# A change to a kernel

A Trainium2 kernel in raw Bass. Each change is traced through the code before it is run; then its result is given, and at the end why.

## The inputs

The reference program's inputs, by name, type and shape:

~~~text
L0_attn_x: float32 [4, 1024, 256]
L0_attn_qkv_w: float32 [256, 768]
L0_attn_qkv_b: float32 [768]
L0_attn_rq_w: float32 [256, 64]
L0_attn_rq_b: float32 [64]
L0_attn_rkv_w: float32 [256, 128]
L0_attn_rkv_b: float32 [128]
L0_attn_rout_w: float32 [64, 256]
L0_attn_rout_b: float32 [256]
L0_attn_out_w: float32 [256, 256]
L0_attn_out_b: float32 [256]
L0_attn_gl_w: float32 [16, 1]
L0_attn_gr_w: float32 [16, 1]
L0_ffn_attn_mask: bool [1024, 1024]
L0_ffn_Wg: float32 [256, 16]
L0_ffn_Wq: float32 [16, 256, 64]
L0_ffn_bq: float32 [16, 64]
L0_ffn_Wkv: float32 [16, 256, 128]
L0_ffn_bkv: float32 [16, 128]
L0_ffn_Wo: float32 [16, 64, 256]
L0_ffn_bo: float32 [256]
L0_ffn_ln_g: float32 [256]
L0_ffn_ln_b: float32 [256]
L0_c: float32 [4, 256]
L0_wmod: float32 [256, 1536]
~~~

## The kernel

This version passes the check below. Parts that the changes do not touch are left out, as marked.

~~~python
from contextlib import ExitStack
import concourse.bass as bass
from concourse import mybir
F32 = mybir.dt.float32
BF16 = mybir.dt.bfloat16
ALU = mybir.AluOpType
ACT = mybir.ActivationFunctionType
AX_X = mybir.AxisListType.X
B, S, D = 4, 1024, 256
P = 128
KC = D // P
H, HD = 16, 16
NB = S // P
NT = B * NB
LH, LT, LD = 4, 64, 64
CH = S // LT
CPB = P // CH
VC = HD + 2
NTERM = 6
KS = NTERM * HD
NP = H // 2
NG = H // 4
RING = 4
QG = P // 4
WIN = P + QG
S_HEADS = ((0, 3), (3, 6), (6, 9), (9, 12), (12, 14), (14, 16))
NS = len(S_HEADS)
LAST_ST, LAST_PV, LAST_MAX = 6, 0, 4
EPS = 1e-5
BIG = -1.0e9
RUNS = ((0, 3), (1, 2), (2, 1))
NRUN = len(RUNS)
LEAD = 4
BASE = 6
Y_BASE = 3
SU_SILU, SU_MODT, SU_ROWS = 3, 9, 22
SU_PRE = SU_ROWS + 17
SU_ALL = SU_PRE + B // 2
SP_LOADED, SP_ZERO, SP_SCALED = 4, 10, 14
SP_ALL = SP_SCALED + B // 2
SA_EXP, SA_QK = 1, 3
C_ID, C_SM, C_SM0, C_RV = 0, P, P + 2 * QG, P + 2 * QG + P
C_RV1 = C_RV + 2 * LD
C_IND = C_RV1 + LD
C_BRK = C_IND + P
C_BD = C_BRK + 1
LTX = LT + S // CH - CPB
C_END = C_BD + LH * LTX
R_V, R_RV = 0, D
R_G, R_B, R_O = R_RV + LD, R_RV + LD + D, R_RV + LD + 2 * D
R_GL, R_GR = R_O + D, R_O + D + HD
R_END = R_GR + HD
def build(nc, x, qk_b, sel, qkv_w, rq_w, rq_b, rkv_w, rk_b, rout_w, rout_b, out_w, c_t, wmod, rows, consts, out):
    ctx = ExitStack()
    with ctx:
        def sb(name, shape, dt=F32):
            return ctx.enter_context(nc.sbuf_tensor(name, shape, dt))
        def bank(name):
            return ctx.enter_context(nc.psum_tensor(name, [P, 512], F32))
        started = {"PE": [], "DVE": [], "ACT": [], "POOL": []}
        def sem(name):
            return ctx.enter_context(nc.semaphore(name))
        def counted(name, engine):
            s = sem(name)
            started[engine].append((s, BASE))
            return s
# ... lines 67 to 79 left out
        brq = sb("brq", [LD, 1])
# ... lines 81 to 95 left out
        half = sb("half", [P, 1])
# ... lines 97 to 99 left out
        bqk = sb("bqk", [P, 2, KC])
        qkf = sb("qkf", [P, 2, KC, 2 * P])
# ... lines 102 to 105 left out
        rqT = sb("rqT", [P, 2, P])
# ... lines 107 to 143 left out
        p_a, p_qkv, p_misc = bank("p_a"), bank("p_qkv"), bank("p_misc")
# ... lines 145 to 149 left out
        mod_rows = nc.dram_tensor("mod_rows", (6, B, D), F32, kind="Internal").ap()
        scr = [nc.dram_tensor(f"scr_{c}", (3, P, KC * 2 * P), BF16, kind="Internal").ap() for c in "qk"]
        loaded_c, loaded_m, loaded_m2 = sem("loaded_c"), sem("loaded_m"), sem("loaded_m2")
        loaded_k, loaded_bd, loaded_w = sem("loaded_k"), sem("loaded_bd"), sem("loaded_w")
        rows_stored, loaded_g, loaded_t = sem("rows_stored"), sem("loaded_g"), sem("loaded_t")
        loaded_q, loaded_x0, loaded_x = sem("loaded_q"), sem("loaded_x0"), sem("loaded_x")
        loaded_x1 = sem("loaded_x1")
        y_stored = [sem("y_stored0"), sem("y_stored1")]
        loaded_b, loaded_1 = sem("loaded_b"), sem("loaded_1")
        terms_stored = [sem("q_terms_stored"), sem("k_terms_stored")]
        stack_loaded = [sem("q_stack_loaded"), sem("k_stack_loaded")]
        su_dve, su_act, su_pe, su_pool = sem("setup_dve"), sem("setup_act"), sem("setup_pe"), sem("setup_pool")
        st1_ready, mv1_ready, ve1_ready = (counted(n, "DVE") for n in ("st1_ready", "mv1_ready", "ve1_ready"))
        rstd1_ready = counted("rstd1_ready", "POOL")
        xn_ready = counted("xn_ready", "DVE")
        hT_psum, hT_ready = counted("hT_psum", "PE"), counted("hT_ready", "ACT")
        pooled_ready = counted("pooled_ready", "DVE")
        qk_psum, qk_copied = counted("qk_psum", "PE"), counted("qk_copied", "DVE")
        v_psum, v_copied = counted("v_psum", "PE"), counted("v_copied", "DVE")
        rqT_ready = counted("rqT_ready", "DVE")
        lat_psum, lat_copied, rvb_ready, bvd_ready = (counted("lat_psum", "PE"), counted("lat_copied", "DVE"),
                                                      counted("rvb_ready", "DVE"), counted("bvd_ready", "DVE"))
        part1_ready, res_ready = counted("part1_ready", "ACT"), counted("res_ready", "POOL")
        part2_ready, part3_ready = counted("part2_ready", "ACT"), counted("part3_ready", "POOL")
        s_psum = [counted(f"s_psum{i}", "PE") for i in range(NS)]
        s_max = [counted(f"s_max{i}", "DVE") for i in range(NS)]
        mT_psum, shift_ready = counted("mT_psum", "PE"), counted("shift_ready", "ACT")
        st_psum = [counted(f"st_psum{i}", "PE") for i in range(NP)]
        exp_done = [counted(f"exp_done{i}", "ACT") for i in range(NP)]
        masked = [counted(f"masked{g}", "POOL") for g in range(NG)]
        pv_psum = [counted(f"pv_psum{g}", "PE") for g in range(NG)]
        ls_psum, lmx_ready, lexp_ready = counted("ls_psum", "PE"), counted("lmx_ready", "DVE"), counted("lexp_ready", "ACT")
        rden_ready = counted("rden_ready", "DVE")
        lpT_psum, lpT_ready = counted("lpT_psum", "PE"), counted("lpT_ready", "ACT")
        loT_psum, loT_ready = counted("loT_psum", "PE"), counted("loT_ready", "DVE")
        rem_psum, rem_ready = counted("rem_psum", "PE"), counted("rem_ready", "ACT")
        oT_ready = counted("oT_ready", "ACT")
        o_psum = counted("o_psum", "PE")
        ssum_ready, srec_ready, local_ready = (counted(n, "DVE") for n in ("ssum_ready", "srec_ready", "local_ready"))
        th_ready = counted("th_ready", "ACT")
        tg_ready, mix_ready = (counted(n, "DVE") for n in ("tg_ready", "mix_ready"))
        dif_ready = counted("dif_ready", "POOL")
        mixT_psum, mixT_ready = counted("mixT_psum", "PE"), counted("mixT_ready", "ACT")
# ... lines 193 to 200 left out
        def done(t):
            return min(t, NT - 1) + 1 + BASE
        def x_of(t):
            return x_all[:, t * D:(t + 1) * D]
        def per_batch(tile, t, width=D):
            return tile[:, (t // NB) * width:(t // NB + 1) * width]
        def heads(ap, k=HD):
            return ap.rearrange("p (h k) -> p h k", k=k)
        def bc(ap, n):
            return ap.unsqueeze(2).to_broadcast([ap.shape[0], ap.shape[1], n])
        def seen(t):
            return LT // 2 if t % NB < NB // 2 else LT
        def values_of(t):
            return bvd[:, t % 2, :, :] if seen(t) == LT else bvd1[:, t % 2:t % 2 + 1, :]
        def by_head(ap, t):
            return ap[:, 0:LH * seen(t)].rearrange("p (h l) -> p h l", h=LH)
        def pair_of(t):
            return t - t % 2
        def halves(t, per):
            return per * (t // 2 + 1 + Y_BASE)
        def term(half, s):
            return terms[:, half, 2 - s if half else s, :, :]
        def q_of(t):
            return qst[:, t // 2 % 2, :, :].rearrange("p h (r n) -> p h r n", n=P)[:, :, t % 2, :]
        def scale_wo(eng, b, setup_sem):
            return eng.tensor_tensor(wo[:, b * KC * D:(b + 1) * KC * D].rearrange("p (k n) -> p k n", k=KC),
                                     wo_in.rearrange("p (k n) -> p k n", k=KC),
                                     ga[:, b * D:(b + 1) * D].unsqueeze(1).to_broadcast([P, KC, D]), ALU.mult)\
                      .then_inc(setup_sem, 1)
        block = ctx.enter_context(nc.Block())
        def stages_of(n):
            return "".join(c for c, t in zip("APQKSTCD", (n + LEAD, n + 3, n + 2, n + 1, n, n - 1, n - 2, n - 3)) if 0 <= t < NT)
        def run(slot):
            for n in range(NT + 3):
                slot(n, stages_of(n))
        def stored(t):
            return 16 * (t // 2 + 1 + Y_BASE)
        @block.sync
        def _(sp):
# ... lines 240 to 246 left out
            sp.dma_start(cst[:, 0:C_BD], consts[:, 0:C_BD]).then_inc(loaded_k, 16)
            sp.dma_start(bqk[:, :, :].rearrange("p j k -> p (j k)"), qk_b).then_inc(loaded_b, 16)
            sp.dma_start(row[:, :], rows.partition_broadcast(P)).then_inc(loaded_k, 16)
            sp.dma_start(x_all[:, 0:2 * D].rearrange("p (t d) -> p t d", d=D),
# ... lines 251 to 258 left out
            def store_rows():
                sp.wait_ge(su_dve, SU_ROWS)
                sp.dma_start(mod_rows.rearrange("j b d -> b j d"), mrow6[:, 0:6, :]).then_inc(rows_stored, 16)
                sp.wait_ge(rows_stored, 16)
                sp.dma_start(ga, mod_rows[0].rearrange("b d -> (b d)").partition_broadcast(P)).then_inc(loaded_g, 16)
                for j, tile in enumerate((obg, s1, c1, g3, b3)):
                    sp.dma_start(tile[:, :], mod_rows[1 + j].rearrange("b d -> (b d)").partition_broadcast(P))\
                      .then_inc(loaded_t, 16)
            def load_batch(b):
                if b > 1:
                    sp.wait_ge(su_dve, SU_ALL)
                    sp.wait_ge(su_pool, SP_ALL)
                sp.dma_start(x_all[:, b * NB * D:(b + 1) * NB * D].rearrange("p (t d) -> p t d", d=D),
                             x[b * NB:(b + 1) * NB].rearrange("t p d -> p t d")).then_inc(loaded_x, 16)
            def store_terms(r):
                half = r % 2
                sp.wait_ge(part3_ready, done(r))
                sp.wait_ge(stack_loaded[half], halves(r - 2, 16 * NRUN))
                sp.dma_start(scr[half].rearrange("t p n -> p t n"), terms[:, half, :, :, :].rearrange("p s b n -> p s (b n)"))\
                  .then_inc(terms_stored[half], 16)
# ... lines 279 to 296 left out
            def store(t):
                sp.wait_ge(y_ready, done(t))
                sp.dma_start(out[t],
                             y[:, t % 2, :]).then_inc(y_stored[t % 2], 16)
            def slot(t, stages):
                r, d = t + 2, t - 3
                Q, D_ = ("Q" in stages, "D" in stages)
                if Q:
                    store_terms(r)
                if Q and t % 2:
                    load_stack(r)
                if D_:
                    store(d)
                if Q and t % 2 == 0:
                    load_stack(r)
# ... lines 312 to 322 left out
        def _(pool):
            for s, v in started["POOL"]:
                pool.sem_inc(s, v)
            for t in (wrq, wrk, wro, mod_t):
                pool.memset(t[:], 0.0).then_inc(su_pool, 1)
            pool.memset(half[:, :], -0.5).then_inc(su_pool, 1)
            for t in (rqT, loT, bvd, pooled, mtok):
                pool.memset(t[:], 0.0).then_inc(su_pool, 1)
            def scale_weights():
                pool.wait_ge(loaded_w, 16 * 9)
                pool.tensor_scalar(wrq[:, :, :], wrq[:, :, :], (LD // LH) ** -0.5, None, ALU.mult).then_inc(su_pool, 1)
                pool.tensor_scalar(brq[:, :], brq[:, :], (LD // LH) ** -0.5, None, ALU.mult).then_inc(su_pool, 1)
                pool.tensor_scalar(wrk[:, :, :], wrk[:, :, :], 1.0 / CH, None, ALU.mult).then_inc(su_pool, 1)
                pool.tensor_scalar(wrv[:, :, :], wrv[:, :, :], 1.0 / CH, None, ALU.mult).then_inc(su_pool, 1)
            def res1(t):
                pool.wait_ge(part1_ready, done(t))
                half = t % 2
                pool.tensor_tensor(qkf[:, half, :, :], qkf[:, half, :, :], term(half, 0), ALU.subtract)\
                    .then_inc(res_ready, 1)
            def part3(t):
                pool.wait_ge(part2_ready, done(t))
                half = t % 2
                pool.tensor_tensor(term(half, 2), qkf[:, half, :, :], term(half, 1), ALU.subtract)\
                    .then_inc(part3_ready, 1)
            def mask(t, g):
                pool.wait_ge(exp_done[2 * g], done(t))
                pool.wait_ge(exp_done[2 * g + 1], done(t))
                own = pr[:, 4 * g:4 * g + 4, 1, :]
                ins = pool.affine_select(out=own, in_=own, compare_op=ALU.is_ge, fill=0.0, base=-1,
                                         pattern=[[0, 4], [1, P]], channel_multiplier=-1)
                if t % NB:
                    prev = pr[:, 4 * g:4 * g + 4, 0, :]
                    ins = pool.affine_select(out=prev, in_=prev, compare_op=ALU.is_ge, fill=0.0, base=-1,
                                             pattern=[[0, 4], [-P, P]], channel_multiplier=P + 1)
                ins.then_inc(masked[g], 1)
            def power(ve_, rstd_, s_ve, s_rstd, t):
                pool.wait_ge(s_ve, done(t))
                pool.tensor_tensor(rstd_[:, :], ve_[:, :], half[:, :], ALU.pow).then_inc(s_rstd, 1)
            def rstd1(t):
                pool.wait_ge(xn_ready, done(t - 1))
                power(ve1, rstd, ve1_ready, rstd1_ready, t)
            def rstd2_of(t):
                power(ve2, rstd2, ve2_ready, rstd2_ready, t)
            def rstd3_of(t):
                power(ve3, rstd3, ve3_ready, rstd3_ready, t)
            def difference(t):
                pool.wait_ge(local_ready, done(t))
                pool.wait_ge(rem_ready, done(t))
                pool.wait_ge(tg_ready, done(t - 1))
                pool.wait_ge(th_ready, done(t - 1))
                pool.tensor_tensor(dif[:, :, :], local[:, :, :], rem[:, t % RING, :, :], ALU.subtract).then_inc(dif_ready, 1)
            def add_bias(t):
                pool.wait_ge(x1_ready, done(t - 1))
                if t == 0:
                    pool.wait_ge(loaded_t, 16 * 5)
                elif t % NB == 0:
                    pool.wait_ge(loaded_x, 16 * (t // NB))
                pool.tensor_tensor(xb[:, :], x_of(t), per_batch(obg, t), ALU.add).then_inc(xb_ready, 1)
            def add_u(t):
                pool.wait_ge(x1_ready, done(t))
                pool.wait_ge(y_ready, done(t - 1))
                pool.tensor_tensor(ux[:, :], x1[:, t % 2, :], per_batch(b3, t), ALU.add).then_inc(ux_ready, 1)
            def slot(t, stages):
                a, r, m, c, d = t + LEAD, t + 2, t - 1, t - 2, t - 3
                A, Q, T, C, D = ("A" in stages, "Q" in stages, "T" in stages, "C" in stages, "D" in stages)
                if Q:
                    res1(r)
                if A:
                    rstd1(a)
                if Q:
                    part3(r)
                if D:
                    add_u(d)
                if C:
                    add_bias(c)
                    difference(c)
                if D:
                    rstd2_of(d)
                if T:
                    mask(m, 0)
                    mask(m, 1)
                    mask(m, 2)
                if D:
                    rstd3_of(d)
                if T:
                    mask(m, 3)
            pool.wait_ge(su_pool, SP_ZERO)
            pool.wait_ge(loaded_k, 32)
            b0, b1, b2, b3_ = 0, 1, 2, 3
# ... lines 412 to 425 left out
        def _(act):
# ... lines 427 to 429 left out
            act.wait_ge(loaded_c, 16)
            act.activation(cs[:, :, :], ct[:, :, :], ACT.Exp, scale=-1.0).then_inc(su_act, 1)
            act.wait_ge(su_pool, SP_LOADED)
            act.dma_start(wrq[:, :, 0:LD], rq_w.rearrange("(k p) n -> p k n", p=P)).then_inc(loaded_w, 16)
            act.dma_start(wrk[:, :, 0:LD], rkv_w[:, 0:LD].rearrange("(k p) n -> p k n", p=P)).then_inc(loaded_w, 16)
            act.dma_start(wrv[:, :, :], rkv_w[:, LD:2 * LD].rearrange("(k p) n -> p k n", p=P)).then_inc(loaded_w, 16)
            act.dma_start(wro[0:LD, :, 0:HD], rout_w.rearrange("p (h k) -> p h k", k=HD)).then_inc(loaded_w, 16)
            act.dma_start(wro[LD:LD + 1, :, 0:HD], rout_b.rearrange("p (h k) -> p h k", k=HD)).then_inc(loaded_w, 16)
            act.dma_start(brq[:, :], rq_b).then_inc(loaded_w, 16)
            act.dma_start(brk[0:LD, :], rk_b).then_inc(loaded_w, 16)
            act.dma_start(wo_in.rearrange("p (k n) -> p k n", k=KC),
                          out_w.rearrange("(k p) n -> p k n", p=P)).then_inc(loaded_w, 16)
            for s, v in started["ACT"]:
                act.sem_inc(s, v)
            act.wait_ge(loaded_q, 16)
            act.activation(wqk[:, :, 0:D], wqk[:, :, 0:D], ACT.Copy, scale=HD ** -0.5).then_inc(su_act, 1)
            act.wait_ge(loaded_b, 16)
            act.activation(bqk[:, 0, :], bqk[:, 0, :], ACT.Copy, scale=HD ** -0.5).then_inc(su_act, 1)
            def modulated(t):
                act.wait_ge(hT_psum, done(t))
                act.wait_ge(v_psum, done(t - 4))
                act.wait_ge(lat_psum, done(t - 4))
                act.wait_ge(qk_psum, done(t - 3))
                for k in range(KC):
                    ins = act.activation(hT[:, t % 4, k, :], p_a[:, k * P:(k + 1) * P], ACT.Identity,
                                         scale=mod_t[:, 8 * (t // NB) + k:8 * (t // NB) + k + 1],
                                         bias=mod_t[:, 8 * (t // NB) + KC + k:8 * (t // NB) + KC + k + 1])
                ins.then_inc(hT_ready, 1)
            def part1(t):
                half = t % 2
                act.wait_ge(qk_copied, done(t))
                act.wait_ge(terms_stored[half], halves(t - 2, 16))
                act.activation(term(half, 0), qkf[:, half, :, :], ACT.Copy).then_inc(part1_ready, 1)
            def part2(t):
                half = t % 2
                act.wait_ge(res_ready, done(t))
                act.activation(term(half, 1), qkf[:, half, :, :], ACT.Copy).then_inc(part2_ready, 1)
            def shift(t):
                act.wait_ge(mT_psum, done(t))
                act.wait_ge(st_psum[LAST_ST], done(t - 4))
                act.activation(q_of(t)[KS:KS + H, :, :], p_pv[KS:KS + H, 0:P // 2].bitcast(BF16).unsqueeze(1).to_broadcast([H, H, P]),
                               ACT.Copy).then_inc(shift_ready, 1)
            def exps(t, i):
                act.wait_ge(st_psum[i], done(t))
                act.wait_ge(pv_psum[i // 2], done(t - 1))
                src = p_y[i % 2][:, :].rearrange("p (h a n) -> p h a n", h=2, a=2)
                if t % NB:
                    act.activation(pr[:, 2 * i:2 * i + 2, :, :], src, ACT.Exp).then_inc(exp_done[i], 1)
                else:
                    act.activation(pr[:, 2 * i:2 * i + 2, 1, :], src[:, :, 1, :], ACT.Exp).then_inc(exp_done[i], 1)
            def out_t(t):
                act.wait_ge(pv_psum[LAST_PV], done(t))
                act.wait_ge(o_psum, done(t - 1))
                act.activation(oT[:, :], p_pv[:, :], ACT.Copy).then_inc(oT_ready, 1)
            def lat_exp(t):
                act.wait_ge(lmx_ready, done(t))
                act.wait_ge(lpT_psum, done(t - 1))
                for h in range(LH):
                    ins = act.activation(by_head(le, t)[:, h, :], by_head(p_a, t)[:, h, :], ACT.Exp, bias=lneg[:, h:h + 1])
                ins.then_inc(lexp_ready, 1)
            def lat_pT(t):
                act.wait_ge(lpT_psum, done(t))
                act.wait_ge(loT_psum, done(t - 1))
                w = LH * seen(t)
                act.activation(lpT[:, 0:w], p_a[:, 0:w], ACT.Copy).then_inc(lpT_ready, 1)
            def remote(t):
                act.wait_ge(rem_psum, done(t))
                act.wait_ge(mix_ready, done(t - RING))
                act.wait_ge(dif_ready, done(t - RING))
                act.activation(rem[:, t % RING, :, :].rearrange("p h k -> p (h k)"), p_qkv[:, 0:D + H], ACT.Copy)\
                   .then_inc(rem_ready, 1)
            def gate_tanh(t):
                act.wait_ge(dif_ready, done(t))
                act.wait_ge(tg_ready, done(t - 1))
                act.activation(th[:, :], dif[:, :, HD], ACT.Tanh, scale=0.5).then_inc(th_ready, 1)
            def mixed_t(t):
                act.wait_ge(mixT_psum, done(t))
                act.wait_ge(out_psum, done(t - 1))
                act.activation(mixT[:, :], p_misc[:, 0:D], ACT.Copy).then_inc(mixT_ready, 1)
            def slot(t, stages):
                a, r, m, c = t + LEAD, t + 2, t - 1, t - 2
                A, Q, S, T, C = ("A" in stages, "Q" in stages, "S" in stages, "T" in stages, "C" in stages)
                if C:
                    out_t(c)
                if Q:
                    part1(r)
                if T:
                    shift(m)
                if Q:
                    part2(r)
                if S:
                    lat_exp(t)
                if T:
                    exps(m, 1)
                    exps(m, 0)
                if A:
                    modulated(a)
                if T:
                    exps(m, 2)
                    exps(m, 3)
                if C:
                    gate_tanh(c)
                if T:
                    remote(m)
                    exps(m, 5)
                    exps(m, 4)
                    exps(m, 7)
                    exps(m, 6)
                if C:
                    mixed_t(c)
                if S:
                    lat_pT(t)
            act.wait_ge(su_dve, SU_MODT)
            act.wait_ge(su_pool, SP_ZERO)
            b0, b1, b2, b3_ = 0, 1, 2, 3
            modulated(b0)
            modulated(b1)
            part1(b0)
            part2(b0)
            modulated(b2)
            part1(b1)
            part2(b1)
            modulated(b3_)
            run(slot)
        @block.tensor
        def _(pe):
            for s, v in started["PE"]:
                pe.sem_inc(s, v)
            pe.wait_ge(su_dve, SU_SILU)
            pe.wait_ge(loaded_m, 16)
            for j in range(2 * KC):
                for k in range(KC):
                    ins = pe.matmul(p_a[:, j * B:(j + 1) * B], wm[:, k, j * P:(j + 1) * P], cs[:, k, :],
                                    start=(k == 0), stop=(k == KC - 1))
            ins.then_inc(su_pe, 1)
            def modulation_rows():
                for j in range(2):
                    for k in range(KC):
                        ins = pe.matmul(p_y[j][0:B, :], cs[:, k, :], wm[:, k, 2 * D + j * 512:2 * D + (j + 1) * 512],
                                        start=(k == 0), stop=(k == KC - 1))
                ins.then_inc(su_pe, 1)
            def ln_t(t):
                pe.wait_ge(xn_ready, done(t))
                pe.wait_ge(lexp_ready, done(t - LEAD))
                pe.wait_ge(hT_ready, done(t - 1))
                for k in range(KC):
                    ins = pe.transpose(p_a[:, k * P:(k + 1) * P], xn[:, t % 2, k * P:(k + 1) * P], ident)
                ins.then_inc(hT_psum, 1)
            def project_half(t):
                pair, half = pair_of(t), t % 2
                pe.wait_ge(hT_ready, done(pair + 1))
                pe.wait_ge(rem_ready, done(t - 4))
                pe.wait_ge(v_copied, done(t - 2))
                pe.wait_ge(qk_copied, done(t - 1))
                r = pair % 4
                for b in range(KC):
                    for k in range(KC):
                        ins = pe.matmul(p_qkv[:, 2 * b * P:2 * (b + 1) * P], wqk[:, k, half * D + b * P:half * D + (b + 1) * P],
                                        hT[:, r:r + 2, k, :], start=(k == 0), stop=(k == KC - 1))
                ins.then_inc(qk_psum, 1)
            def project_v(t):
                pe.wait_ge(hT_ready, done(t))
                pe.wait_ge(rem_ready, done(t - 3))
                pe.wait_ge(qk_copied, done(t + 1))
                for k in range(KC):
                    ins = pe.matmul(p_qkv[:, 0:H * (HD + 1)], hT[:, t % 4, k, :],
                                    wv[:, k, :, :].rearrange("p h k -> p (h k)"), start=(k == 0), stop=(k == KC - 1))
                ins.then_inc(v_psum, 1)
            def project_lat(t):
# ... lines 599 to 605 left out
                for k in range(KC):
                    for j in range(0, P, w):
                        ins = pe.matmul(p_a[j:j + w, 3 * P:3 * P + LD], pooled[:, k, 0:w], wrv[:, k, :],
                                        start=(k == 0), stop=(k == KC - 1), tile_position=(0, j))
                ins.then_inc(lat_psum, 1)
            def scores(t, i):
                if i < 2 and t % 2 == 0:
# ... lines 613 to 638 left out
            def max_t(t):
                pe.wait_ge(s_max[LAST_MAX], done(t))
                pe.wait_ge(oT_ready, done(t - 1))
                pe.transpose(p_pv[:, 0:P // 2].bitcast(BF16), mtok[:, :], ident_bf[:, :]).then_inc(mT_psum, 1)
            def scores_t(t, i):
                pe.wait_ge(shift_ready, done(t))
                pe.wait_ge(exp_done[(i - 2) % NP], done(t if i >= 2 else t - 1))
                n = t
                for h in (2 * i, 2 * i + 1):
                    at = (h % 2) * 2 * P
                    q = q_of(t)[0:KS + H, h, :]
                    if n % NB:
                        pe.matmul(p_y[i % 2][:, at:at + P], kst[0:KS + H, h, (n - 1) % NB, :], q, start=True, stop=True)
                    ins = pe.matmul(p_y[i % 2][:, at + P:at + 2 * P], kst[0:KS + H, h, n % NB, :], q,
                                    start=True, stop=True)
                ins.then_inc(st_psum[i], 1)
            def sum_v(t, g):
                pe.wait_ge(masked[g], done(t))
                pe.wait_ge(oT_ready, done(t - 1))
                n = t
                for a in range(0 if n % NB else 1, 2):
                    for j in range(4):
                        h = 4 * g + j
                        ins = pe.matmul(p_pv[32 * j:32 * j + VC, g * P:(g + 1) * P], vp[:, (n - 1 + a) % RING, h, :],
                                        pr[:, h, a, :], start=(a == 0 or n % NB == 0), stop=(a == 1),
                                        tile_position=(0, 32 * j))
                ins.then_inc(pv_psum[g], 1)
            def lat_scores(t):
                pe.wait_ge(rqT_ready, done(t))
                pe.wait_ge(lat_copied, done(t))
                pe.wait_ge(rvb_ready, done(t))
                pe.wait_ge(lpT_ready, done(t - 1))
                w = LH * seen(t)
                pe.matmul(p_a[:, 0:w], rqT[:, t % 2, :], bd[:, t % 2, 0:w],
                          start=True, stop=True).then_inc(ls_psum, 1)
            def lat_p_t(t):
                pe.wait_ge(lexp_ready, done(t))
                pe.wait_ge(rqT_ready, done(t + 1))
                pe.wait_ge(lat_copied, done(t + 1))
                pe.wait_ge(rvb_ready, done(t + 1))
                for k in range(LH * seen(t) // P):
                    ins = pe.transpose(p_a[:, k * P:(k + 1) * P], le[:, k * P:(k + 1) * P], ident)
                ins.then_inc(lpT_psum, 1)
            def lat_out_t(t):
                pe.wait_ge(lpT_ready, done(t))
                pe.wait_ge(bvd_ready, done(t))
                pe.wait_ge(x1_ready, done(t - 2))
                chunks = LH * seen(t) // P
                for k in range(chunks):
                    ins = pe.matmul(p_misc[:, 0:P], values_of(t)[:, k, :], lpT[:, k * P:(k + 1) * P],
                                    start=(k == 0), stop=(k == chunks - 1))
                ins.then_inc(loT_psum, 1)
            def lat_remote(t):
                pe.wait_ge(loT_ready, done(t))
                pe.wait_ge(v_copied, done(t + 2))
                pe.matmul(p_qkv[:, 0:D + H], loT[:, :], wro[:, :, :].rearrange("p h k -> p (h k)"), start=True, stop=True).then_inc(rem_psum, 1)
            def out_tokens(t):
                pe.wait_ge(oT_ready, done(t))
                pe.wait_ge(loT_ready, done(t + 1))
                pe.wait_ge(x1_ready, done(t - 1))
                for g in range(4):
                    ins = pe.transpose(p_misc[:, g * P:(g + 1) * P], oT[:, g * P:(g + 1) * P], ident)
                ins.then_inc(o_psum, 1)
            def mixed_t(t):
                pe.wait_ge(mix_ready, done(t))
                pe.wait_ge(local_ready, done(t))
                for k in range(KC):
                    ins = pe.transpose(p_misc[:, k * P:(k + 1) * P], mix[:, k * P:(k + 1) * P], ident)
                ins.then_inc(mixT_psum, 1)
            def project_out(t):
                pe.wait_ge(mixT_ready, done(t))
                pe.wait_ge(su_dve, SU_ALL)
                pe.wait_ge(su_pool, SP_ALL)
                for k in range(KC):
                    ins = pe.matmul(p_misc[:, 0:D], mixT[:, k * P:(k + 1) * P],
                                    wo[:, (t // NB * KC + k) * D:(t // NB * KC + k + 1) * D],
                                    start=(k == 0), stop=(k == KC - 1))
                ins.then_inc(out_psum, 1)
            def slot(t, stages):
                a, h, k, m, c = t + LEAD, t + 3, t + 1, t - 1, t - 2
                A, PR, K, S, T, C = ("A" in stages, "P" in stages, "K" in stages, "S" in stages, "T" in stages, "C" in stages)
                if S:
                    scores(t, 1)
                if T:
                    max_t(m)
                if S:
                    scores(t, 0)
                    lat_scores(t)
                if T:
                    lat_out_t(m)
                if S:
                    scores(t, 3)
                if K:
                    project_v(k)
                if T:
                    scores_t(m, 1)
                if C:
                    out_tokens(c)
                if T:
                    scores_t(m, 0)
                if S:
                    scores(t, 2)
                if A:
                    ln_t(a)
                if T:
                    lat_remote(m)
                if S:
                    scores(t, 5)
                if T:
                    scores_t(m, 3)
                    scores_t(m, 2)
                if K:
                    project_lat(k)
                if T:
                    scores_t(m, 5)
                    scores_t(m, 4)
                if PR:
                    project_half(h)
                if T:
                    scores_t(m, 7)
                    scores_t(m, 6)
                if S:
                    lat_p_t(t)
                    scores(t, 4)
                if C:
                    mixed_t(c)
                if T:
                    sum_v(m, 1)
                if C:
                    project_out(c)
                if T:
                    sum_v(m, 3)
                    sum_v(m, 2)
                    sum_v(m, 0)
            pe.wait_ge(su_dve, SU_MODT)
            b0, b1, b2, b3_ = 0, 1, 2, 3
            ln_t(b0)
            pe.wait_ge(su_act, SA_QK)
            ln_t(b1)
            project_half(b0)
# ... lines 779 to 784 left out
            project_v(b0)
            pe.wait_ge(su_pool, SP_SCALED)
            project_lat(b0)
            project_half(b2)
# ... lines 789 to 792 left out
        def _(dve):
# ... lines 794 to 796 left out
            def setup(*instructions):
                for ins in instructions:
                    ins.then_inc(su_dve, 1)
                count[0] += len(instructions)
                dve.wait_ge(su_dve, count[0])
            dve.wait_ge(su_act, SA_EXP)
            setup(dve.tensor_scalar(cs[:, :, :], cs[:, :, :], 1.0, None, ALU.add))
            setup(dve.reciprocal(cs[:, :, :], cs[:, :, :]))
# ... lines 805 to 811 left out
            dve.wait_ge(su_pe, 1)
            dve.wait_ge(su_pool, SP_LOADED)
            mt = mod_t[:, :].rearrange("p (b j) -> p j b", j=8)
            setup(dve.tensor_scalar(mt[:, 0:KC, 0:B], p_a[:, KC * B:2 * KC * B].rearrange("p (j b) -> p j b", b=B),
# ... lines 816 to 818 left out
            def weights():
                dve.wait_ge(su_pool, SP_ZERO)
                glb = row[:, R_GL:R_GL + HD].unsqueeze(1)
                grb = row[:, R_GR:R_GR + HD].unsqueeze(1)
# ... lines 823 to 845 left out
            def modulation_rows():
                dve.wait_ge(su_pe, 2)
                g_in = [p_y[0][0:B, 0:D], p_y[1][0:B, D:2 * D]]
                g = [mrow6[:, 0, :], mrow6[:, 6, :]]
                g_abs = [mrow6[:, 1, :], mrow6[:, 7, :]]
                g_sign = [mrow6[:, 4, :], mrow6[:, 5, :]]
                setup(*[dve.tensor_scalar(g_sign[j], g_in[j], 0.0, 2.0, ALU.is_ge, ALU.mult) for j in range(2)],
                      *[dve.tensor_scalar(g_abs[j], g_in[j], -1.0, 0.25, ALU.mult, ALU.max) for j in range(2)],
                      dve.tensor_copy(mrow6[:, 2, :], p_y[0][0:B, D:2 * D]),
                      dve.tensor_scalar(mrow6[:, 3, :], p_y[1][0:B, 0:D], 1.0, None, ALU.add))
                setup(*[dve.tensor_tensor(g_abs[j], g_in[j], g_abs[j], ALU.max) for j in range(2)])
                setup(*[dve.scalar_tensor_tensor(out=g[j], in0=g_sign[j], scalar=-1.0, in1=g_abs[j], op0=ALU.add, op1=ALU.mult)
                        for j in range(2)])
                setup(dve.tensor_tensor(mrow6[:, 1, :], row[0:B, R_O:R_O + D], g[0], ALU.mult),
                      dve.tensor_tensor(mrow6[:, 4, :], row[0:B, R_G:R_G + D], g[1], ALU.mult),
                      dve.tensor_tensor(mrow6[:, 5, :], row[0:B, R_B:R_B + D], g[1], ALU.mult))
                assert count[0] == SU_ROWS
            def bn1(t):
                if t >= NB and t % NB == 0:
                    dve.wait_ge(loaded_x, 16 * (t // NB))
                dve.bn_stats(st[:, :], x_of(t)).then_inc(st1_ready, 1)
            def bn2(t):
                dve.wait_ge(x1_ready, done(t))
                dve.bn_stats(st2[:, :], x1[:, t % 2, :]).then_inc(st2_ready, 1)
            def bn3(t):
                dve.wait_ge(h2_ready, done(t))
                dve.bn_stats(st3[:, :], h2[:, :]).then_inc(st3_ready, 1)
            def moments(s_stats, st_, mv_, s_mv, t):
                dve.wait_ge(s_stats, done(t))
                dve.bn_aggr(mv_[:, :], st_[:, :]).then_inc(s_mv, 1)
            def moments1(t):
                dve.wait_ge(xn_ready, done(t - 1))
                moments(st1_ready, st, mv, mv1_ready, t)
            def moments2(t):
                moments(st2_ready, st2, mv2, mv2_ready, t)
            def moments3(t):
                moments(st3_ready, st3, mv3, mv3_ready, t)
            def add_eps(s_mv, mv_, ve_, s_ve, t):
                dve.wait_ge(s_mv, done(t))
                dve.tensor_scalar(ve_[:, :], mv_[:, 1:2], EPS, None, ALU.add).then_inc(s_ve, 1)
            def add_eps1(t):
                add_eps(mv1_ready, mv, ve1, ve1_ready, t)
            def add_eps2(t):
                add_eps(mv2_ready, mv2, ve2, ve2_ready, t)
            def add_eps3(t):
                add_eps(mv3_ready, mv3, ve3, ve3_ready, t)
            def norm1(t):
                dve.wait_ge(rstd1_ready, done(t))
                dve.wait_ge(hT_psum, done(t - 2))
                dve.tensor_scalar(xn[:, t % 2, :], x_of(t), mv[:, 0:1], rstd[:, :], ALU.subtract, ALU.mult)\
                   .then_inc(xn_ready, 1)
            def pool_tokens(t):
                dve.wait_ge(hT_ready, done(t))
                dve.wait_ge(lat_psum, done(t - 1))
                n = t % NB
                new = slice(n * CPB, (n + 1) * CPB)
                dve.tensor_reduce(pooled[:, :, new], hT[:, t % 4, :, :].rearrange("p k (c s) -> p k c s", s=CH),
                                  AX_X, ALU.add).then_inc(pooled_ready, 1)
            def copy_qk(t):
                half = t % 2
                dve.wait_ge(qk_psum, done(t))
                dve.wait_ge(part3_ready, done(t - 2))
                dve.tensor_tensor(qkf[:, half, :, :], p_qkv[:, :].rearrange("p (b n) -> p b n", b=KC),
                                  bc(bqk[:, half, :], 2 * P), ALU.add).then_inc(qk_copied, 1)
            def copy_v(t):
                dve.wait_ge(v_psum, done(t))
                dve.wait_ge(pv_psum[LAST_PV], done(t - 3))
                dve.tensor_tensor(vp[:, t % RING, :, 0:HD + 1], heads(p_qkv[:, 0:H * (HD + 1)], HD + 1), bv[:, :, :],
                                  ALU.add).then_inc(v_copied, 1)
            def copy_rq(t):
                dve.wait_ge(lat_psum, done(t))
                dve.wait_ge(ls_psum, done(t - 2))
                dve.tensor_scalar(rqT[0:LD, t % 2, :], p_a[0:LD, 0:P], brq[:, :], None, ALU.add).then_inc(rqT_ready, 1)
            def copy_rk(t):
                dve.wait_ge(lat_psum, done(t))
                dve.wait_ge(ls_psum, done(t - 2))
                w = seen(t)
                at = LTX - LT - t % NB * CPB
                dve.scalar_tensor_tensor(out=by_head(bd[:, t % 2, :], t),
                                         in0=p_a[:, 2 * P:2 * P + w].unsqueeze(1).to_broadcast([P, LH, w]), scalar=brk[:, :],
                                         in1=cst[:, C_BD:C_END].rearrange("p (h l) -> p h l", h=LH)[:, :, at:at + w],
                                         op0=ALU.add, op1=ALU.mult).then_inc(lat_copied, 1)
            def copy_rv(t):
                dve.wait_ge(lat_psum, done(t))
                dve.tensor_tensor(rvb[:, :], p_a[:, 3 * P:3 * P + LD], row[:, R_RV:R_RV + LD], ALU.add).then_inc(rvb_ready, 1)
            def spread_rv(t):
                dve.wait_ge(rvb_ready, done(t))
                dve.wait_ge(loT_psum, done(t - 2))
                if seen(t) < LT:
                    ins = dve.tensor_tensor(bvd1[:, t % 2, 0:LD], rvb[:, :], cst[:, C_RV1:C_RV1 + LD], ALU.mult)
                else:
                    ins = dve.tensor_tensor(bvd[:, t % 2, :, 0:LD], rvb[:, :].unsqueeze(1).to_broadcast([P, 2, LD]),
                                            cst[:, C_RV:C_RV + 2 * LD].rearrange("p (k l) -> p k l", k=2), ALU.mult)
                ins.then_inc(bvd_ready, 1)
            def maxima(t, i):
                dve.wait_ge(s_psum[i], done(t))
                dve.wait_ge(mT_psum, done(t - 1))
                h0, h1 = S_HEADS[i]
                w = WIN if t % NB else P
                dve.tensor_reduce(mtok[:, KS + h0:KS + h1], p_x[i % 2][:, 0:(h1 - h0) * w].rearrange("p (h n) -> p h n", n=w),
                                  AX_X, ALU.max, negate=True).then_inc(s_max[i], 1)
            def lat_max(t):
                dve.wait_ge(ls_psum, done(t))
                dve.wait_ge(lexp_ready, done(t - 1))
                dve.tensor_reduce(lneg[:, :], by_head(p_a, t), AX_X, ALU.max, negate=True).then_inc(lmx_ready, 1)
            def lat_recip(t):
                dve.wait_ge(loT_psum, done(t))
                dve.reciprocal(rden[:, :], p_misc[LD:2 * LD, 0:P]).then_inc(rden_ready, 1)
            def lat_norm(t):
                dve.wait_ge(rden_ready, done(t))
                dve.wait_ge(rem_psum, done(t - 1))
                if t % NB:
                    dve.tensor_tensor(loT[0:LD, :], p_misc[0:LD, 0:P], rden[:, :], ALU.mult).then_inc(loT_ready, 1)
                else:
                    dve.tensor_scalar(loT[0:LD, 0:CH], rden[:, 0:CH], 0.0, None, ALU.mult)
                    dve.tensor_tensor(loT[0:LD, CH:P], p_misc[0:LD, CH:P], rden[:, CH:P], ALU.mult).then_inc(loT_ready, 1)
            def prob_sum(t):
                dve.wait_ge(o_psum, done(t))
                dve.tensor_scalar(ssum[:, :], heads(p_misc[:, :], 32)[:, :, HD + 1], 1e-30, None, ALU.max)\
                   .then_inc(ssum_ready, 1)
            def prob_recip(t):
                dve.wait_ge(ssum_ready, done(t))
                dve.reciprocal(srec[:, :], ssum[:, :]).then_inc(srec_ready, 1)
            def local_out(t):
                dve.wait_ge(srec_ready, done(t))
                dve.wait_ge(dif_ready, done(t - 1))
                dve.tensor_tensor(local[:, :, :], heads(p_misc[:, :], 32)[:, :, 0:HD + 1], bc(srec[:, :], HD + 1), ALU.mult)\
                   .then_inc(local_ready, 1)
            def gate_dif(t):
                dve.wait_ge(th_ready, done(t))
                dve.wait_ge(dif_ready, done(t))
                dve.wait_ge(mixT_psum, done(t - 1))
                dve.scalar_tensor_tensor(out=heads(mix[:, :]), in0=bc(th[:, :], HD), scalar=1.0, in1=dif[:, :, 0:HD],
                                         op0=ALU.add, op1=ALU.mult).then_inc(tg_ready, 1)
            def mix_heads(t):
                dve.wait_ge(tg_ready, done(t))
                dve.scalar_tensor_tensor(out=heads(mix[:, :]), in0=heads(mix[:, :]), scalar=0.5,
                                         in1=rem[:, t % RING, :, 0:HD], op0=ALU.mult, op1=ALU.add).then_inc(mix_ready, 1)
            def first_residual(t):
                dve.wait_ge(out_psum, done(t))
                dve.wait_ge(xb_ready, done(t))
                dve.wait_ge(ux_ready, done(t - 2))
                dve.tensor_tensor(x1[:, t % 2, :], p_misc[:, 0:D], xb[:, :], ALU.add).then_inc(x1_ready, 1)
            def scale2(t):
                dve.wait_ge(mv2_ready, done(t))
                dve.wait_ge(y_ready, done(t - 1))
                dve.scalar_tensor_tensor(out=h2a[:, :], in0=x1[:, t % 2, :], scalar=mv2[:, 0:1], in1=per_batch(c1, t),
                                         op0=ALU.subtract, op1=ALU.mult).then_inc(h2a_ready, 1)
            def shift2(t):
                dve.wait_ge(rstd2_ready, done(t))
                dve.wait_ge(h2a_ready, done(t))
                dve.wait_ge(h3_ready, done(t - 1))
                dve.scalar_tensor_tensor(out=h2[:, :], in0=h2a[:, :], scalar=rstd2[:, :], in1=per_batch(s1, t),
                                         op0=ALU.mult, op1=ALU.add).then_inc(h2_ready, 1)
            def scale3(t):
                dve.wait_ge(mv3_ready, done(t))
                dve.wait_ge(h2_ready, done(t))
                dve.scalar_tensor_tensor(out=h3[:, :], in0=h2[:, :], scalar=mv3[:, 0:1], in1=per_batch(g3, t),
                                         op0=ALU.subtract, op1=ALU.mult).then_inc(h3_ready, 1)
            def finish(t):
                dve.wait_ge(rstd3_ready, done(t))
                dve.wait_ge(h3_ready, done(t))
                dve.wait_ge(ux_ready, done(t))
                dve.wait_ge(y_stored[t % 2], stored(t - 2))
                dve.scalar_tensor_tensor(out=y[:, t % 2, :], in0=h3[:, :], scalar=rstd3[:, :], in1=ux[:, :],
                                         op0=ALU.mult, op1=ALU.add).then_inc(y_ready, 1)
            def slot(t, stages):
                a, h, k, m, c, d = t + LEAD, t + 3, t + 1, t - 1, t - 2, t - 3
                A, PR, K, S, T, C, D = ("A" in stages, "P" in stages, "K" in stages, "S" in stages, "T" in stages,
# ... lines 1015 to 1041 left out
                if C:
                    prob_recip(c)
                if D:
                    add_eps2(d)
                if C:
                    local_out(c)
                if D:
                    scale2(d)
                if S:
                    maxima(t, 5)
                    maxima(t, 2)
                if D:
                    shift2(d)
                if D:
                    bn3(d)
                if K:
                    copy_rq(k)
                if D:
                    moments3(d)
                if K:
                    copy_rk(k)
                if C:
                    gate_dif(c)
                if K:
                    copy_rv(k)
                if D:
                    add_eps3(d)
                if C:
                    mix_heads(c)
                if D:
                    scale3(d)
                if K:
                    spread_rv(k)
                if PR:
                    copy_qk(h)
                if S:
                    maxima(t, 4)
                if D:
                    finish(d)
                if C:
                    first_residual(c)
            dve.wait_ge(loaded_x0, 16)
            b0, b1, b2, b3_ = 0, 1, 2, 3
            bn1(b0)
            moments1(b0)
            add_eps1(b0)
            bn1(b1)
            norm1(b0)
            moments1(b1)
            add_eps1(b1)
            norm1(b1)
            dve.wait_ge(su_act, SA_QK)
            copy_qk(b0)
            dve.wait_ge(loaded_x1, 16)
            bn1(b2)
            moments1(b2)
            add_eps1(b2)
            copy_qk(b1)
            norm1(b2)
            modulation_rows()
            bn1(b3_)
            moments1(b3_)
            add_eps1(b3_)
            weights()
            norm1(b3_)
            pool_tokens(b0)
            copy_v(b0)
            dve.wait_ge(loaded_bd, 16)
            copy_rv(b0)
            copy_rk(b0)
            copy_rq(b0)
            spread_rv(b0)
            copy_qk(b2)
            dve.wait_ge(loaded_g, 16)
            for b in range(B // 2, B):
                scale_wo(dve, b, su_dve)
                count[0] += 1
            assert count[0] == SU_ALL, count[0]
            run(slot)
def constants():
    import numpy as np
    c = np.zeros((P, C_END), np.float32)
    i, j = np.arange(P)[:, None], np.arange(P)[None, :]
    c[:, C_ID:C_ID + P] = i == j
    w, e = i % QG, np.arange(QG)[None, :]
    c[:, C_SM:C_SM + QG] = np.where(e >= w, 0, BIG)
    c[:, C_SM + QG:C_SM + 2 * QG] = np.where(e < w, 0, BIG)
    c[:, C_SM0:C_SM0 + P] = np.where((j < i) | ((i == 0) & (j == 0)), 0, BIG)
# ... lines 1130 to 1146 left out
def kernel(**inputs):
# ... lines 1148 to 1175 left out
    args = [nc.dram_tensor(f"in_{k}", v.shape, mybir.dt.from_np(v.dtype), kind="ExternalInput").ap()
            for k, v in arrays.items()]
    out = nc.dram_tensor("out_y", (NT, P, D), F32, kind="ExternalOutput").ap()
# ... lines 1179 to 1182 left out
~~~

## The check

Each version is built for the chip and then run in the instruction-level simulator with its race detector on. The run must end, and the outputs must be finite and agree with the reference within bounds. A version can fail by a data race, a semaphore race, a deadlock, NaN or inf, wrong values, a read of memory that it has not written, or a refusal by the build. The simulator fills memory that was never written with NaN and refuses most reads of bytes that still belong to an earlier tile. The race detector takes semaphore waits and drains, with what follows from them, as order. Queue order serves between TensorE's matmuls and transposes, except in the row-tile case below; on another engine it does not order a compute instruction's write after an earlier compute instruction's read, whatever the distance. It also counts as data races, when nothing orders them, two engines on one PSUM bank and 32-partition quadrant, reads included; two matmuls from different row tiles of one tiling mode into one bank and quadrant; and two Pool instructions in which different Q7 cores both read or both write the same 16 partitions, the cores being counted from each operand's start partition. A wait on an engine's compute instruction covers its earlier compute instructions. Most reads of SBUF or PSUM bytes last written under another tensor's name are refused, padding included.

## Change 1, to the kernel above

~~~diff
--- before.py
+++ after.py
@@ -164,9 +164,9 @@
         xn_ready = counted("xn_ready", "DVE")
         hT_psum, hT_ready = counted("hT_psum", "PE"), counted("hT_ready", "ACT")
         pooled_ready = counted("pooled_ready", "DVE")
-        qk_psum, qk_copied = counted("qk_psum", "PE"), counted("qk_copied", "DVE")
+        qk_psum, qk_copied = counted("qk_psum", "PE"), counted("qk_copied", "ACT")
         v_psum, v_copied = counted("v_psum", "PE"), counted("v_copied", "DVE")
-        rqT_ready = counted("rqT_ready", "DVE")
+        rqT_ready = counted("rqT_ready", "ACT")
         lat_psum, lat_copied, rvb_ready, bvd_ready = (counted("lat_psum", "PE"), counted("lat_copied", "DVE"),
                                                       counted("rvb_ready", "DVE"), counted("bvd_ready", "DVE"))
         part1_ready, res_ready = counted("part1_ready", "ACT"), counted("res_ready", "POOL")
@@ -455,6 +455,18 @@
                                          scale=mod_t[:, 8 * (t // NB) + k:8 * (t // NB) + k + 1],
                                          bias=mod_t[:, 8 * (t // NB) + KC + k:8 * (t // NB) + KC + k + 1])
                 ins.then_inc(hT_ready, 1)
+            def copy_qk(t):
+                half = t % 2
+                act.wait_ge(qk_psum, done(t))
+                act.wait_ge(part3_ready, done(t - 2))
+                for b in range(KC):
+                    ins = act.activation(qkf[:, half, b, :], p_qkv[:, 2 * b * P:2 * (b + 1) * P], ACT.Identity,
+                                         bias=bqk[:, half, b:b + 1])
+                ins.then_inc(qk_copied, 1)
+            def copy_rq(t):
+                act.wait_ge(lat_psum, done(t))
+                act.wait_ge(ls_psum, done(t - 2))
+                act.activation(rqT[0:LD, t % 2, :], p_a[0:LD, 0:P], ACT.Identity, bias=brq[:, :]).then_inc(rqT_ready, 1)
             def part1(t):
                 half = t % 2
                 act.wait_ge(qk_copied, done(t))
@@ -507,8 +519,9 @@
                 act.wait_ge(out_psum, done(t - 1))
                 act.activation(mixT[:, :], p_misc[:, 0:D], ACT.Copy).then_inc(mixT_ready, 1)
             def slot(t, stages):
-                a, r, m, c = t + LEAD, t + 2, t - 1, t - 2
-                A, Q, S, T, C = ("A" in stages, "Q" in stages, "S" in stages, "T" in stages, "C" in stages)
+                a, h, r, k, m, c = t + LEAD, t + 3, t + 2, t + 1, t - 1, t - 2
+                A, PR, Q, K, S, T, C = ("A" in stages, "P" in stages, "Q" in stages, "K" in stages, "S" in stages, "T" in stages,
+                                        "C" in stages)
                 if C:
                     out_t(c)
                 if Q:
@@ -531,8 +544,14 @@
                     gate_tanh(c)
                 if T:
                     remote(m)
+                if K:
+                    copy_rq(k)
+                if T:
                     exps(m, 5)
                     exps(m, 4)
+                if PR:
+                    copy_qk(h)
+                if T:
                     exps(m, 7)
                     exps(m, 6)
                 if C:
@@ -544,12 +563,17 @@
             b0, b1, b2, b3_ = 0, 1, 2, 3
             modulated(b0)
             modulated(b1)
+            copy_qk(b0)
             part1(b0)
+            copy_qk(b1)
             part2(b0)
             modulated(b2)
             part1(b1)
             part2(b1)
             modulated(b3_)
+            act.wait_ge(su_pool, SP_SCALED)
+            copy_rq(b0)
+            copy_qk(b2)
             run(slot)
         @block.tensor
         def _(pe):
@@ -901,21 +925,11 @@
                 new = slice(n * CPB, (n + 1) * CPB)
                 dve.tensor_reduce(pooled[:, :, new], hT[:, t % 4, :, :].rearrange("p k (c s) -> p k c s", s=CH),
                                   AX_X, ALU.add).then_inc(pooled_ready, 1)
-            def copy_qk(t):
-                half = t % 2
-                dve.wait_ge(qk_psum, done(t))
-                dve.wait_ge(part3_ready, done(t - 2))
-                dve.tensor_tensor(qkf[:, half, :, :], p_qkv[:, :].rearrange("p (b n) -> p b n", b=KC),
-                                  bc(bqk[:, half, :], 2 * P), ALU.add).then_inc(qk_copied, 1)
             def copy_v(t):
                 dve.wait_ge(v_psum, done(t))
                 dve.wait_ge(pv_psum[LAST_PV], done(t - 3))
                 dve.tensor_tensor(vp[:, t % RING, :, 0:HD + 1], heads(p_qkv[:, 0:H * (HD + 1)], HD + 1), bv[:, :, :],
                                   ALU.add).then_inc(v_copied, 1)
-            def copy_rq(t):
-                dve.wait_ge(lat_psum, done(t))
-                dve.wait_ge(ls_psum, done(t - 2))
-                dve.tensor_scalar(rqT[0:LD, t % 2, :], p_a[0:LD, 0:P], brq[:, :], None, ALU.add).then_inc(rqT_ready, 1)
             def copy_rk(t):
                 dve.wait_ge(lat_psum, done(t))
                 dve.wait_ge(ls_psum, done(t - 2))
@@ -1054,8 +1068,6 @@
                     shift2(d)
                 if D:
                     bn3(d)
-                if K:
-                    copy_rq(k)
                 if D:
                     moments3(d)
                 if K:
@@ -1072,8 +1084,6 @@
                     scale3(d)
                 if K:
                     spread_rv(k)
-                if PR:
-                    copy_qk(h)
                 if S:
                     maxima(t, 4)
                 if D:
@@ -1090,13 +1100,10 @@
             moments1(b1)
             add_eps1(b1)
             norm1(b1)
-            dve.wait_ge(su_act, SA_QK)
-            copy_qk(b0)
             dve.wait_ge(loaded_x1, 16)
             bn1(b2)
             moments1(b2)
             add_eps1(b2)
-            copy_qk(b1)
             norm1(b2)
             modulation_rows()
             bn1(b3_)
@@ -1109,9 +1116,7 @@
             dve.wait_ge(loaded_bd, 16)
             copy_rv(b0)
             copy_rk(b0)
-            copy_rq(b0)
             spread_rv(b0)
-            copy_qk(b2)
             dve.wait_ge(loaded_g, 16)
             for b in range(B // 2, B):
                 scale_wo(dve, b, su_dve)
~~~

### Trace

1. The diff, hunk by hunk.
- Hunk 1: `qk_copied` and `rqT_ready` move from the "DVE" list to the "ACT" list; only the engine that raises them to `BASE` = 6 changes.
- Hunk 2: ACT gains `copy_qk` (reads `p_qkv`, `bqk`; writes `qkf`) and `copy_rq` (reads `p_a[0:LD, 0:P]`, `brq`; writes `rqT`).
- Hunks 3 and 4: the ACT slot gets stages K and PR; `copy_rq(k)` follows `remote(m)`, `copy_qk(h)` follows `exps(m, 4)`.
- Hunk 5: the ACT prologue gets `copy_qk(b0)`, `copy_qk(b1)`, a wait on `su_pool >= SP_SCALED`, `copy_rq(b0)`, `copy_qk(b2)`.
- Hunk 6: DVE loses both definitions.
- Hunks 7 and 8: the DVE slot loses both calls.
- Hunks 9 and 10: the DVE prologue loses the four calls and `dve.wait_ge(su_act, SA_QK)`.

2. Start values. ACT runs `for s, v in started["ACT"]: act.sem_inc(s, v)` in its setup, so both semaphores still reach 6. The first ACT increment of `qk_copied` comes later in the same stream. A wait for `done(0)` = 7 needs both contributions. The start values are sound.

3. Operands. `p_qkv[:, 2*b*P:2*(b+1)*P]` is 128×256 fp32, columns 0:256 and 256:512; `qkf[:, half, b, :]` is 128×256; the bias `bqk[:, half, b:b+1]` is 128×1. This matches the old `bc(bqk[:, half, :], 2 * P)` sum. `copy_rq` has 64 partitions on input, output and `brq` ([LD, 1]). ScalarE reads PSUM and takes a per-partition bias, so each operand is legal.

4. First writers. `bqk[:, 0, :]` is scaled by ACT itself with `.then_inc(su_act, 1)`, the third increment. Is that write ordered before the read in `copy_qk(0)`, now that DVE's wait is gone? `copy_qk(0)` waits `qk_psum >= 7`, raised by `project_half(b0)`, which PE issues after `pe.wait_ge(su_act, SA_QK)`. The chain through PE closes it. `brq` is scaled on Pool, and `act.wait_ge(su_pool, SP_SCALED)` with 14 precedes `copy_rq(b0)`. The `rqT` memset is covered by `act.wait_ge(su_pool, SP_ZERO)`.

5. `qkf` reuse. `copy_qk(t)` waits `part3_ready >= done(t - 2)`; `part3(t-2)` waited `part2_ready`, so Pool's and ACT's earlier reads of that half are finished. For t = 2 the wait is 7, met after `part2(b0)`, which stands earlier in the prologue. `part1(t)` keeps its wait on `qk_copied`, which rides on the last activation and covers the first.

6. Bank `p_qkv`. Writers: `project_half`, `project_v`, `lat_remote` on PE. Readers: ACT `copy_qk`, ACT `remote`, DVE `copy_v`. Can ACT `copy_qk(t)` overlap DVE `copy_v`? `project_half(t)` waits `v_copied >= done(t - 2)`, and `project_v(t - 1)` waits `qk_copied >= done(t)`. So `copy_qk(t)` lies after `copy_v(t-2)` and before `copy_v(t-1)`. `lat_remote(m)` waits `v_copied >= done(m + 2)`, which follows `project_v(m+2)` and so `copy_qk(m+3)`. At the end, `project_v(31)` waits `done(32)` = `done(31)` = 38, the last copy. This bank stays ordered.

7. Bank `p_a`. It is one `bank("p_a")`, [128, 512] fp32, 2 KiB per partition, a single PSUM bank. After `project_lat(t)` there are three readers:
- ACT `copy_rq(t)`: `p_a[0:LD, 0:P]`, partitions 0 to 63, quadrants 0 and 1; waits `lat_psum >= done(t)`, `ls_psum >= done(t - 2)`.
- DVE `copy_rk(t)`: `p_a[:, 2 * P:2 * P + w]`, all four quadrants; the same two waits.
- DVE `copy_rv(t)`: `p_a[:, 3 * P:3 * P + LD]`, all four quadrants; waits `lat_psum >= done(t)`.
Before the change all three ran on DVE. Now two engines read quadrants 0 and 1 of one bank. The Trainium skill, "PSUM — Partial Sum Buffer", states that a ScalarE read with a VectorE read on one bank and quadrant collides, even at disjoint columns; the check counts it as a data race.

8. Does anything order them for t = 0? Both sides are released by `lat_psum >= 7`. On ACT, between that wait and the read stands only `ls_psum >= done(-2)` = 5, already met by the start value 6. The earlier ACT waits are `su_pool >= 14` and those of `modulated(3)`: `hT_psum >= done(3)`, which follows `norm1(b3_)` on DVE, a point before `copy_rv(b0)` in the DVE stream. `project_lat(b0)` cannot depend on `copy_rv(0)` or `copy_rk(0)`, since they wait for it. So DVE's reads are not ordered before `copy_rq(0)`.

9. The other direction. The DVE prologue runs `pool_tokens(b0)`, `copy_v(b0)`, `loaded_bd`, `copy_rv(b0)`, `copy_rk(b0)`. Besides `loaded_bd`, its waits are `hT_ready >= 7`, `lat_psum >= done(-1)` = 6, `v_psum >= 7`, `pv_psum[0] >= done(-3)` = 4, `lat_psum >= 7`, `ls_psum >= 5`. None names `rqT_ready`. The next ACT increment after `copy_rq(0)` is `qk_copied` = 9 from `copy_qk(b2)`. `project_v(b0)` waits only `qk_copied >= done(1)` = 8, so `v_psum` = 7 does not carry it. Hence ACT's read of `p_a` and DVE's two reads of `p_a` are unordered in the prologue. This is a bank conflict at t = 0.

10. Middle and last trips. In slot 10, k = 11: `lat_psum >= 18` releases ACT `copy_rq(11)` and DVE `copy_rk(11)`, `copy_rv(11)`. Between `copy_rk` and `copy_rv` DVE runs `gate_dif(8)`, waiting `th_ready`, raised by `gate_tanh(8)`, which ACT issues before `copy_rq(11)`; that orders nothing after the copy. Only PE waits for `rqT_ready` (`lat_scores`, `lat_p_t`). Slot 30 with k = 31 repeats the pattern at 38. The first part of the DVE slot is left out; the finding in step 9 does not use it.

11. Could a deadlock come before the conflict? ACT order: `copy_qk(0)` needs `project_half(0)`, which needs `hT_ready >= done(1)` = 8 from `modulated(b1)`, issued earlier. `copy_qk(1)` needs `project_half(1)`, which waits `qk_copied >= 7`, already raised. `modulated(2)` needs `ln_t(2)` and `norm1(2)`; DVE now has fewer waits before it. `copy_rq(0)` stands after `modulated(3)`, which needs `ln_t(3)`; `project_v(0)` waits on neither. The PE prologue lines 779 to 784, the waits of `project_lat` and the Pool prologue are left out.

12. Deadlock in the slots. `copy_rq(k)` needs `project_lat(k)`, which PE issues after `scores_t(m, 2)`; that waits `exp_done[0]`, raised earlier in ACT's slot. `copy_qk(h)` needs `project_half(h)`, which waits `rem_ready >= done(h - 4)` = `done(m)` from `remote(m)`, also earlier, and follows `scores_t(m, 4)`, which needs `exps(m, 2)`. `lat_p_t(t)` waits `rqT_ready >= done(t + 1)`, raised before ACT's `lat_pT(t)`. The printed lines form no cycle.

13. Weighing. Start values, operands, `qkf` and `p_qkv` hold. One fault is certain on every schedule as a missing order: ACT `copy_rq(0)` against DVE `copy_rv(0)` and `copy_rk(0)` on bank `p_a`, quadrants 0 and 1, met in the prologue. No printed line gives a deadlock ahead of it. The run should stop with a data race on `p_a`.

Verdict before the run: it fails with a data race (chance of passing: 3 in 100).

### Result

The version failed with a data race.

~~~text
PsumBankConflict: PSUM bank conflict (core 0): Activation READ(p_a) and the earlier DVE READ(p_a) both use PSUM bank 0, partitions 0-31, and nothing orders them: the earlier instruction is DVE instruction #58 and engine Activation is only synchronized with DVE instructions through #56.
Prior Instruction I-11639 : DVE TensorTensor wait:S[lat_psum]>=7 out=[dt.float32@rvb_set:[[64, 128], [1, 64]]] in=[dt.float32@p_a_set+384:[[512, 128], [1, 64]], dt.float32@row_set+256:[[1120, 128], [1, 64]]] op=AluOpType.add  update:S[rvb_ready]++1
Current Instruction I-1706 : ACT Activation wait:S[ls_psum]>=5 out=[dt.float32@rqT_set:[[256, 64], [1, 128]]] in=[dt.float32@p_a_set:[[512, 64], [1, 128]], dt.float32@brq_set:[[1, 64], [1, 1]], 1, 0] func=ActivationFunctionType.Identity  update:S[rqT_ready]++1
~~~

## Trying a fix

Steps 7 to 9 found it: ACT `copy_rq(0)`, past `ls_psum` >= 5, against DVE #58 (`copy_rv(0)`, `lat_psum` >= 7) on `p_a`, ordered only through #56. ACT must wait for `rvb_ready` and `lat_copied`; a wait inside `copy_rq` serves every tile.

~~~diff
--- before.py
+++ after.py
@@ -467,4 +467,6 @@
                 act.wait_ge(lat_psum, done(t))
                 act.wait_ge(ls_psum, done(t - 2))
+                act.wait_ge(lat_copied, done(t))
+                act.wait_ge(rvb_ready, done(t))
                 act.activation(rqT[0:LD, t % 2, :], p_a[0:LD, 0:P], ACT.Identity, bias=brq[:, :]).then_inc(rqT_ready, 1)
             def part1(t):
~~~

Both DVE reads of `p_a` then precede ACT's, and `lat_scores` still waits for all three. The new risk is a deadlock: before `copy_rv(k)`, `gate_dif(c)` needs `gate_tanh(c)`, which ACT issues before `copy_rq(k)`, and no printed DVE wait there needs a later ACT instruction. Left-out waits, or an order that DVE's removed waits carried, could still show a second fault; both look less likely than a pass. Chance of passing: 85 in 100.

The patched version passed the check.

The run confirms that the two waits in `copy_rq` order the pair and that the feared deadlock and second fault do not arise; the patched version was not run on a chip. It cures the fault and keeps both copies on ACT, giving up the overlap of `copy_rq` with the two DVE reads. The prologue runs `copy_rv` first and the slots `copy_rk`, so neither wait alone serves both places. No other printed place needs mending.

## Why change 1 failed

The rule is the check's: two engines on one PSUM bank and quadrant need an order, reads included. The Trainium skill, "PSUM — Partial Sum Buffer", agrees: such reads raise `PSUM_COLLISION`, and the readers mostly get wrong data. A chip is harmed whenever the two overlap. Before the change all three readers that `lat_psum` releases ran on DVE, and that one engine was the protection.

The trace in hindsight. The forecast was right. Steps 7 to 9 decided it, and they hold. The twin conflict with `copy_rk(0)` and the repeats of step 10 were not reached; the patched version orders them too, since its waits stand inside `copy_rq`. Steps 8 and 11 leaned on left-out lines, the PE prologue and the waits of `project_lat`; the failing run settles that they gave no order for the pair and no earlier deadlock. The patched version keeps `copy_qk` on ACT, so its ordering on `bqk`, `qkf` and `p_qkv` from steps 4 to 6 holds under the check.

To carry over. When a PSUM evacuation moves from VectorE to ScalarE, list every access, read or write, that another engine makes to the same bank and quadrant, and look first at the readers that the same matmul semaphore releases. Disjoint columns do not separate them; a chain of waits must order the two engines, or the accesses must stay on one engine or go to different banks or quadrants.
